# A change to a kernel

A Trainium2 kernel in Tile for eight cores. Each change is traced through the code before it is run; then its result is given, and at the end why.

## The inputs

From the reference program:

~~~python
kernel_name = 'mk_prb_d1_jaxref_r4_ee1492'
~~~

The reference program's inputs, by name, type and shape, before any split over the cores:

~~~text
L0_attn_x: bfloat16 [8, 1024, 256]
L0_attn_W1: bfloat16 [256, 1024]
L0_attn_b1: bfloat16 [1024]
L0_attn_W2: bfloat16 [256, 256]
L0_attn_b2: bfloat16 [256]
L0_attn_gamma: bfloat16 [256]
L0_attn_beta: bfloat16 [256]
L0_ffn_ln1_g: bfloat16 [256]
L0_ffn_ln1_b: bfloat16 [256]
L0_ffn_w1: bfloat16 [1024, 256]
L0_ffn_b1: bfloat16 [1024]
L0_ffn_ln2_g: bfloat16 [1024]
L0_ffn_ln2_b: bfloat16 [1024]
L0_ffn_w2: bfloat16 [256, 1024]
L0_ffn_b2: bfloat16 [256]
~~~

## The kernel

This version passes the check below. Parts that the changes do not touch are left out, as marked.

~~~python
import concourse.tile as tile
import concourse.bass as bass
from concourse import mybir
from concourse.masks import make_identity
F32 = mybir.dt.float32
BF = mybir.dt.bfloat16
I32 = mybir.dt.int32
ALU = mybir.AluOpType
ACTF = mybir.ActivationFunctionType
AX = mybir.AxisListType
EPS = 1e-5
GROUP = [list(range(8))]
# ... lines 13 to 18 left out
def _kernel(tc, ins, outs):
    nc = tc.nc
    P = 128
    x_d = ins["L0_attn_x"]
    out_v = outs[0].rearrange("r (p j) d -> p r (j d)", p=P)
    with (
        tc.tile_pool(name="cst", bufs=1) as cst,
        tc.tile_pool(name="wrk", bufs=4) as wrk,
        tc.tile_pool(name="big", bufs=1) as big,
        tc.tile_pool(name="att", bufs=4) as attp,
        tc.tile_pool(name="evr", bufs=2) as evp,
        tc.tile_pool(name="psu", bufs=2, space=bass.MemoryType.PSUM) as psu,
        tc.tile_pool(name="psa", bufs=1, space=bass.MemoryType.PSUM) as psa,
        tc.tile_pool(name="psm", bufs=1, space=bass.MemoryType.PSUM) as psm,
    ):
        def misc(shape, dt=F32):
            return psm.tile(shape, dt, name="misc")
        x_sb = cst.tile([P, 8, 256], BF, name="x_sb")
# ... lines 37 to 46 left out
        def vload(eng, nm):
            n = ins[nm].shape[0] // P
            eng.dma_start(out=vecs[vo[nm]:vo[nm] + n, :], in_=ins[nm].rearrange("(a b) -> a b", b=P))
        nc.sync.dma_start(out=x_sb[:, 0:2, :], in_=xv[:, 0:2, :])
        nc.scalar.dma_start(out=x_sb[:, 2:4, :], in_=xv[:, 2:4, :])
# ... lines 52 to 60 left out
        nc.sync.dma_start(out=x_sb[:, 4:8, :], in_=xv[:, 4:8, :])
# ... lines 62 to 68 left out
        W2_sb = cst.tile([P, 2, 256], BF, name="W2_sb")
        nc.sync.dma_start(out=W2_sb[:], in_=ins["L0_attn_W2"].rearrange("(c p) d -> p c d", p=P))
# ... lines 71 to 75 left out
        nc.vector.memset(epst[:], EPS)
        nc.scalar.activation(dum[:], epst[:], ACTF.Sqrt, scale=1.0)
        pidx = cst.tile([P, 1], I32, name="pidx")
        nc.gpsimd.iota(pidx[:], pattern=[[0, 1]], base=0, channel_multiplier=1)
        mhalf = cst.tile([P, 8], F32, name="mhalf")
        nc.gpsimd.memset(mhalf[:], -0.5)
        ident = cst.tile([P, P], BF, name="ident")
        make_identity(nc, ident[:])
# ... lines 84 to 86 left out
        warm = misc([P, 512])
# ... lines 88 to 94 left out
        c1024 = cst.tile([P, P], BF, name="c1024")
        cmean = cst.tile([P, P], F32, name="cmean")
        def vzero(lo, hi):
            nc.gpsimd.memset(vpad[:, lo:hi, :].rearrange("p a b -> p (a b)").bitcast(F32), 0.0)
        def late_consts():
            nc.vector.tensor_scalar(pbit[:], pidx[:], 27, 31, op0=ALU.logical_shift_left, op1=ALU.logical_shift_right)
            nc.vector.tensor_copy(masks[:, 1:2], pbit[:])
            nc.vector.tensor_scalar(masks[:, 0:1], masks[:, 1:2], -1.0, 1.0, op0=ALU.mult, op1=ALU.add)
# ... lines 103 to 105 left out
        def later_consts():
            vzero(4, 8)
            nc.gpsimd.memset(c256[:], 1.0 / 256)
            nc.gpsimd.memset(c1024[:], 1.0 / 1024)
# ... lines 110 to 115 left out
        xn = cst.tile([P, 8, 256], BF, name="xn")
        xnT = cst.tile([P, 4, 2, 256], BF, name="xnT")
# ... lines 118 to 121 left out
        def ln_stat(j):
            st = wrk.tile([P, 6], F32, name="bst")
            nc.vector.bn_stats(st[:], x_sb[:, j, :])
            nc.vector.bn_aggr(mv[:, j, :], st[:])
        def ln_r(j0, nj):
            ve = wrk.tile([P, 4], F32, name="ve")
            nc.gpsimd.tensor_scalar(ve[:, 0:nj], mv[:, j0:j0 + nj, 1], EPS, None, op0=ALU.add)
            nc.gpsimd.tensor_tensor(r1[:, j0:j0 + nj], ve[:, 0:nj], mhalf[:, 0:nj], op=ALU.pow)
        def ln_x(j):
            nc.vector.tensor_scalar(xn[:, j, :], x_sb[:, j, :], mv[:, j, 0:1], r1[:, j:j + 1],
                                    op0=ALU.subtract, op1=ALU.mult)
        def ln_r_act(j0, nj):
            sd = wrk.tile([P, 2], F32, name="sd")
            nc.scalar.activation(sd[:], mv[:, j0:j0 + nj, 1], ACTF.Sqrt, bias=epst[:], scale=1.0)
            return sd
        def bn(j):
            st = wrk.tile([P, 6], F32, name="bst")
            nc.vector.bn_stats(st[:], x_sb[:, j, :])
            return st
        def agg(j, st):
            nc.vector.bn_aggr(mv[:, j, :], st[:])
        st0 = bn(0)
        st1 = bn(1)
        agg(0, st0)
        agg(1, st1)
        sd01 = ln_r_act(0, 2)
        nc.scalar.activation(dum[:], epst[:], ACTF.Silu, scale=1.0)
        st2 = bn(2)
        nc.vector.reciprocal(r1[:, 0:2], sd01[:])
        tpb = misc([P, 8], BF)
        nc.tensor.transpose(tpb[:], b1r[:], ident[0:8, 0:8])
        ln_x(0)
        ln_x(1)
        nc.vector.tensor_copy(b1T[:], tpb[:])
        def tp_pair(jj, tp):
            for j in (2 * jj, 2 * jj + 1):
                for c in range(2):
                    o = (2 * c + j % 2) * P
                    nc.tensor.transpose(tp[:, o:o + P], xn[:, j, c * P:(c + 1) * P], ident[:])
        def tp_evac(jj, tp):
            nc.vector.tensor_copy(xnT[:, jj, :, :].rearrange("p c t -> p (c t)"), tp)
        tp0 = psa.tile([P, 1024], BF, name="av")
        tp_pair(0, tp0)
        tp_evac(0, tp0[:, 0:512])
        st3 = bn(3)
        agg(2, st2)
        agg(3, st3)
        ln_r(2, 2)
        later_consts()
        qT = cst.tile([P, 2, 1024], BF, name="qT")
        kT = cst.tile([P, 2, 1024], BF, name="kT")
        km = cst.tile([P, 2, 2, 1024], BF, name="km")
        uT = cst.tile([P, 2, 1024], BF, name="uT")
        PROJ = {"q": (qT, 512), "k": (kT, 768), "u": (uT, 0)}
        def proj_mm(o, nm, c, t0, n):
            base = PROJ[nm][1]
            for kc in range(2):
                rhs = xnT[:, t0 // 256, kc, :] if n == 256 else xnT[:, t0 // 256:t0 // 256 + 2, kc, :]
                nc.tensor.matmul(o[:, 0:n], lhsT=W1_sb[:, kc, base + c * P: base + (c + 1) * P], rhs=rhs,
                                 start=kc == 0, stop=kc == 1)
        def proj_evac(src, nm, c, t0, n):
            dst, base = PROJ[nm]
            nc.scalar.activation(dst[:, c, t0:t0 + n], src, ACTF.Silu, bias=b1T[:, base // P + c:base // P + c + 1], scale=1.0)
            if nm == "k":
                for par in range(2):
                    nc.vector.tensor_scalar(km[:, c, par, t0:t0 + n], kT[:, c, t0:t0 + n],
                                            masks[:, par:par + 1], None, op0=ALU.mult)
        def v_bank(pt, j0):
            for i in range(2):
                o = pt[:, i * 256:(i + 1) * 256]
                for kc in range(2):
                    nc.tensor.matmul(o, lhsT=xnT[:, j0 // 2, kc, i * P:(i + 1) * P], rhs=W1_sb[:, kc, 256:512],
                                     start=kc == 0, stop=False)
                nc.tensor.matmul(o, lhsT=ones_bf[:, 0:P], rhs=bv_pad[:], start=False, stop=True)
        def v_evac(pt, j0):
            src = pt.rearrange("p (b h e) -> p b h e", b=2, e=16)
            dst = vpad[:, j0:j0 + 2, :].rearrange("p j (h f) -> p j h f", f=144)[:, :, :, 0:16]
            nc.scalar.activation(dst, src, ACTF.Silu, scale=1.0)
        def proj_unit(*items):
            st = {}
            def S():
                pt = st["pt"] = psu.tile([P, 3, 512], F32, name="u")
                for bank, it in enumerate(items):
                    if it[0] == "v":
                        v_bank(pt[:, bank, :], it[1])
                    else:
                        proj_mm(pt[:, bank, :], *it)
            def A():
                pt = st["pt"]
                i = 0
                while i < len(items):
                    it = items[i]
                    if it[0] == "v":
                        v_evac(pt[:, i, :], it[1])
                        i += 1
                    else:
                        nm, c, t0, n = it
                        k = i + 1
                        while k < len(items) and items[k][0:3] == (nm, c, t0 + n):
                            n += items[k][3]
# ... lines 222 to 228 stand in the diff
        xc = cst.tile([P, 8, 256], F32, name="xc")
        hT = cst.tile([P, 2, 1024], BF, name="hT")
        gT = cst.tile([P, 8, 1024], BF, name="gT")
        F_sb = cst.tile([P, 8, 258], F32, name="F_sb")
        wt1 = cst.tile([P, 8, 256], BF, name="wt1")
        wt2 = cst.tile([P, 2, 1024], BF, name="wt2")
        wg2 = w1_sb
        wga = cst.tile([P, 2, 256], BF, name="wga")
        cv = cst.tile([P, 256], F32, name="cv")
        ghs = cst.tile([P, 4], F32, name="ghs")
        rs = [cst.tile([P, 4], F32, name="rs%d" % i) for i in range(2)]
        thr = cst.tile([P, 4], F32, name="thr")
        def rowsum(w, i, hh):
            nc.vector.tensor_reduce(rs[i][:, hh:hh + 1], w[:, hh * 512:(hh + 1) * 512], axis=AX.X, op=ALU.add,
                                    apply_absolute_value=True)
        def mean_scale(i):
            pm = misc([P, 4])
            nc.tensor.matmul(pm[:], lhsT=cmean[:], rhs=rs[i][:], start=True, stop=True)
            nc.vector.tensor_reduce(s12[:, i:i + 1], pm[:], axis=AX.X, op=ALU.add)
            nc.vector.tensor_scalar(s12[:, i:i + 1], s12[:, i:i + 1], EPS, None, op0=ALU.max)
            nc.vector.tensor_scalar(thr[:, 2 * i:2 * i + 1], s12[:, i:i + 1], 0.5, None, op0=ALU.mult)
            nc.vector.tensor_scalar(thr[:, 2 * i + 1:2 * i + 2], s12[:, i:i + 1], -0.5, None, op0=ALU.mult)
        def ternary(dst, w, i, hh):
            sl = slice(hh * 512, (hh + 1) * 512)
            neg = wrk.tile([P, 512], BF, name="neg")
            nc.vector.tensor_scalar(neg[:], w[:, sl], thr[:, 2 * i + 1:2 * i + 2], None, op0=ALU.is_lt)
            nc.vector.scalar_tensor_tensor(dst[:, sl], w[:, sl], thr[:, 2 * i:2 * i + 1], neg[:],
                                           op0=ALU.is_gt, op1=ALU.subtract)
        def xn2_tile(j):
            t = wrk.tile([P, 256], BF, name="xn2")
            nc.vector.tensor_scalar(t[:], x_sb[:, j, :], mv[:, j, 0:1], r12[:, j:j + 1],
                                    op0=ALU.subtract, op1=ALU.mult)
            return t
        queue = []
        w1f = w1_sb[:].rearrange("p c d -> p (c d)")
        w2f = w2_sb[:].rearrange("p c h -> p (c h)")
        wt1f = wt1[:].rearrange("p c d -> p (c d)")
        wt2f = wt2[:].rearrange("p c h -> p (c h)")
# ... lines 267 to 297 stand in the diff
            nc.vector.tensor_copy(vT[:], tpv[:])
            for c in range(2):
                nc.gpsimd.tensor_scalar(bb[:, c, :], ones_bf[:, 0:P], vcol("L0_attn_beta", c), None, op0=ALU.mult)
            for hc in range(8):
                nc.gpsimd.tensor_scalar(bb[:, 2 + hc, :], ones_bf[:, 0:P], vcol("L0_ffn_ln2_b", hc), None, op0=ALU.mult)
        def second_norm():
            vv = wrk.tile([P, 8], F32, name="vv")
            nc.gpsimd.tensor_mul(vv[:], r1[:], r1[:])
            nc.gpsimd.tensor_mul(vv[:], vv[:], mv[:, :, 1])
            nc.gpsimd.tensor_scalar(vv[:], vv[:], EPS, None, op0=ALU.add)
            nc.gpsimd.tensor_tensor(vv[:], vv[:], mhalf[:], op=ALU.pow)
            nc.gpsimd.tensor_mul(r12[:], r1[:], vv[:])
        def scale1():
            mean_scale(0)
            for k in range(2):
                nm = ("L0_ffn_ln1_g", "L0_ffn_ln1_b")[k]
# ... lines 314 to 338 stand in the diff
        def wga_make():
            for c in range(2):
                nc.vector.tensor_scalar(wga[:, c, :], W2_sb[:, c, :], vcol("L0_attn_gamma", c), None, op0=ALU.mult)
            nc.vector.tensor_add(cv[:], b2_bc[:, 0, :], b2_bc[:, 1, :])
        def W2c_make():
            cm = misc([P, 256])
            for c in range(2):
                nc.tensor.matmul(cm[:], lhsT=c256[:], rhs=wga[:, c, :], start=c == 0, stop=c == 1)
            cms = big.tile([P, 256], F32, name="cms")
            nc.vector.tensor_copy(cms[:], cm[:])
            for c in range(2):
                nc.gpsimd.tensor_sub(W2c[:, c, 0:256], wga[:, c, :], cms[:])
        def W2f_make():
# ... lines 352 to 438 stand in the diff
            def part(j, hh):
                if hh == 0:
                    pf[j] = misc([P, 258])
                    gj = gT[:, :, j * P:(j + 1) * P]
                    pf[j, 1] = attp.tile([P, 8, P], BF, name="gsq", bufs=2)
                    nc.vector.tensor_mul(pf[j, 1][:], gj, gj)
                for hc in range(4 * hh, 4 * hh + 4):
                    nc.tensor.matmul(pf[j][:, 0:257], lhsT=gT[:, hc, j * P:(j + 1) * P], rhs=W2f[:, hc, :],
                                     start=hc == 0, stop=hc == 7)
            def sums(j):
                part(j, 1)
                for hc in range(8):
                    nc.tensor.matmul(pf[j][:, 257:258], lhsT=pf[j, 1][:, hc, :], rhs=ones_bf[:, 0:1],
                                     start=hc == 0, stop=hc == 7)
                nc.vector.tensor_copy(F_sb[:, j, :], pf[j][:])
            def factor(j0):
                sl = slice(j0, j0 + 4)
                rr = wrk.tile([P, 4], F32, name="rr")
                rsqrt_from(rr[:], F_sb[:, sl, 256], F_sb[:, sl, 257], 1024, EPS, 4)
                nc.gpsimd.tensor_mul(rF[:, sl], rr[:], s12[:, 1:2].to_broadcast([P, 4]))
            def fold(j):
                nc.vector.scalar_tensor_tensor(xc[:, j, :], F_sb[:, j, 0:256], rF[:, j:j + 1], xc[:, j, :],
# ... lines 461 to 468 stand in the diff
                    for jj in range(4):
                        add(0, 396, fold, jj)
            for jj in range(4, 8):
                add(0, 396, fold, jj)
        zT = cst.tile([P, 2, 1024], BF, name="zT")
        zsq = cst.tile([P, 2, 1024], BF, name="zsq")
        Y_sb = F_sb
        rY = cst.tile([P, 8], F32, name="rY")
        yo = xn
        def y_matmul(py, q0, m, part=None):
            lo = q0 % P
            hi = lo + m
            for c in range(2):
                if part is None or part == c:
                    nc.tensor.matmul(py[lo:hi, 0:257], lhsT=zT[:, c, q0:q0 + m], rhs=W2c[:, c, :], start=c == 0, stop=c == 1)
        def q_matmul(py, q0, m):
            lo = q0 % P
            hi = lo + m
            for c in range(2):
                nc.tensor.matmul(py[lo:hi, 257:258], lhsT=zsq[:, c, q0:q0 + m], rhs=ones_bf[:, 0:1],
                                 start=c == 0, stop=c == 1)
        def bg_out(q0, n):
            m = min(n, P)
            lo = q0 % P
            hi = lo + m
            j0, nj = q0 // P, (n + P - 1) // P
            def ymul(j):
                py = misc([P, 258])
                y_matmul(py, j * P + lo, m)
                q_matmul(py, j * P + lo, m)
                nc.vector.tensor_copy(Y_sb[lo:hi, j, :], py[lo:hi, :])
            def factor():
                sl = slice(j0, j0 + nj)
                rsqrt_from(rY[lo:hi, sl], Y_sb[lo:hi, sl, 256], Y_sb[lo:hi, sl, 257], 256, EPS * 2.0 ** 20, nj, lo=lo, hi=hi)
            def fin(j):
                nc.vector.scalar_tensor_tensor(yo[lo:hi, j, :], Y_sb[lo:hi, j, 0:256], rY[lo:hi, j:j + 1], xc[lo:hi, j, :],
                                               op0=ALU.mult, op1=ALU.add)
            for j in range(j0, j0 + nj):
                add(800, 333, ymul, j)
            add(0, 300, factor)
            gap()
            for j in range(j0, j0 + nj):
                add(0, 396, fin, j)
                if nj == 1 or (j - j0) % 2 == 1:
                    add(0, 0, gather, j - min(1, nj - 1), min(2, nj), lo, hi)
        tail = {}
        def tail_pre(q0, m):
            py = tail["py"] = misc([P, 258])
            y_matmul(py, q0, m, 0)
        def tail_out(q0, m):
# ... lines 519 to 526 stand in the diff
        def gather(j0, nj, lo, hi):
            ev = evp.tile([P, 8, nj * 256], BF, name="ev%d_%d" % (nj, lo), bufs=nj)
            src = yo[lo:hi, j0:j0 + nj, :].rearrange("p j d -> p (j d)")
            with tc.collective(replica_groups=GROUP, shared_outs=[ev[lo:hi]], sems=1) as cc:
                (recv,) = cc.sems
                cc.remote_dma_broadcast_einops(ev[lo:hi], src, remote_sem=recv, repeat="R p f -> S p R f")
                cc.wait_inc(recv, 16, acquire=[ev[lo:hi]])
            nc.sync.dma_start(out=out_v[lo:hi, :, j0 * 256:(j0 + nj) * 256], in_=ev[lo:hi])
        def att_unit(blocks):
            st = {}
            def S():
                ut = st["ut"] = psu.tile([P, 3, 512], F32, name="u")
                for ki in range(max(512 // b["n"] for b in blocks)):
                    for i, b in enumerate(blocks):
                        n = b["n"]
                        if ki >= 512 // n:
                            continue
                        c, g, par = b["c"], b["g"], b["par"]
                        kt = b["kt0"] + ki
                        nc.tensor.matmul(ut[:, i, ki * n:(ki + 1) * n],
                                         lhsT=km[32 * g:32 * g + 32, c, par, kt * P:(kt + 1) * P],
                                         rhs=qT[32 * g:32 * g + 32, c, b["q0"]:b["q0"] + n],
                                         start=True, stop=True)
            def A():
                nb = len(blocks)
                at = st["at"] = attp.tile([P, 3, 512], BF, name="at")
                nc.scalar.activation(at[:, 0:nb, :].rearrange("p a b -> p (a b)"),
                                     st["ut"][:, 0:nb, :].rearrange("p a b -> p (a b)"), ACTF.Silu, scale=1.0)
            def V(part, tiled):
                at = st["at"]
                s0 = blocks[0]["sec"]
                mine = [(i, b) for i, b in enumerate(blocks) if (b["sec"] is s0) == (part == 0)]
                if not mine:
                    return
                sec = mine[0][1]["sec"]
                if sec["av"] is None:
                    sec["av"] = psa.tile([P, 512], F32, name="av")
                    tiled = False
                n = sec["n"]
                nk = 512 // n
                order = [(ki, i, b) for ki in range(nk) for i, b in mine]
                for ki, i, b in order:
                    hh = 2 * b["g"] + b["par"]
                    base = b["c"] * 1152 + hh * P
                    lo, hi = (32 * b["g"], 32 * b["g"] + 32) if tiled and sec["left"] > 1 else (0, P)
                    nc.tensor.matmul(sec["av"][lo:hi, 0:n], lhsT=vpad[:, b["kt0"] + ki, base + lo:base + hi],
                                     rhs=at[:, i, ki * n:(ki + 1) * n],
                                     start=sec["left"] == 64, stop=sec["left"] == 1)
# ... lines 575 to 581 stand in the diff
            if pend:
                units.append(att_unit(list(pend)))
                pend.clear()
        def section(q0, n, c, specials=None, last=False):
            nk = 512 // n
            def done(sec):
                nc.vector.tensor_mul(zT[:, c, q0:q0 + n], sec["av"][:, 0:n], uT[:, c, q0:q0 + n])
                nc.vector.tensor_mul(zsq[:, c, q0:q0 + n], zT[:, c, q0:q0 + n], zT[:, c, q0:q0 + n])
                if c == 1:
                    if last:
                        tail_out(q0, n)
                    else:
                        bg_out(q0, n)
            sec = {"av": None, "left": 64, "done": done, "n": n}
            cnt = 0
            for ktg in range(8 // nk):
                for par in range(2):
# ... lines 599 to 605 stand in the diff
                            flush()
# ... lines 607 to 647 stand in the diff
        section(896, 64, 0)
        section(896, 64, 1)
        section(960, 64, 0)
        section(960, 64, 1, last=True)
# ... lines 652 to 683 stand in the diff
~~~

## The check

Each version is built for the chip and then run in the instruction-level simulator with its race detector on. The run must end, and the outputs must be finite and agree with the reference within bounds. A version can fail by a data race, a semaphore race, a deadlock, NaN or inf, wrong values, a read of memory that it has not written, or a refusal by the build. The simulator fills memory that was never written with NaN and refuses most reads of bytes that still belong to an earlier tile. Tile gives a tile its slot at its first write; tiles of one tag take their slots in the order in which the code first writes them, while other ready work may be reordered; a deadlock over slots is found when the kernel is built.

## Change 1, to the kernel above

~~~diff
--- before.py
+++ after.py
@@ -222,7 +222,15 @@
                             k += 1
                         proj_evac(pt[:, i:k, :].rearrange("p a b -> p (a b)")[:, 0:n], nm, c, t0, n)
                         i = k
-            return (S, A, None, True)
+            runs = []
+            for it in items:
+                if it[0] != "v" and runs and runs[-1][0] != "v" and it[0:3] == (runs[-1][0], runs[-1][1], runs[-1][2] + runs[-1][3]):
+                    runs[-1] = runs[-1][0:3] + (runs[-1][3] + it[3],)
+                else:
+                    runs.append(it)
+            return dict(S=S, A=A, V=None, att=False,
+                        s=110 + sum(790 if it[0] == "v" else it[3] * 1.03 for it in items),
+                        a=sum(480 if it[0] == "v" else 145 + it[3] / 1.2 for it in runs))
         s12 = cst.tile([P, 4], F32, name="s12")
         wq1 = cst.tile([P, 2, 1024], BF, name="wq1")
         wq2 = cst.tile([P, 8, 256], BF, name="wq2")
@@ -267,31 +275,37 @@
         xn2 = {}
         bb = big.tile([P, 10, P], BF, name="bb")
         def add(pe, dve, fn, *args):
-            queue.append((pe, dve, fn, args))
+            queue.append((pe * 0.515 + 130 if pe else 0, dve, fn, args))
         def gap():
-            add(0, 9999, lambda: None)
-        def step_bg(busy):
+            add(0, -1, None)
+        late = {"pe": 0.0, "dve": 0.0}
+        def step_bg(room, span, before):
             pe = dve = cnt = 0
             while queue:
                 p, d, fn, args = queue[0]
-                if p and (busy or cnt):
+                if d < 0:
+                    if cnt == 0:
+                        queue.pop(0)
                     break
-                if cnt and dve + d > 1150:
+                if p and (cnt or p > room or late["dve"] > before + 200):
+                    break
+                if cnt and late["dve"] + dve + d > span + 200:
+                    break
+                if not cnt and not p and late["dve"] > span:
                     break
                 queue.pop(0)
                 fn(*args)
                 pe += p
                 dve += d
                 cnt += 1
+            late["dve"] = max(0.0, late["dve"] + dve - span)
             return pe
         def xnT_half1():
-            tp = misc([P, 2, 512], BF)
-            for j in range(4, 8):
-                for c in range(2):
-                    o = (2 * c + j % 2) * P
-                    nc.tensor.transpose(tp[:, j // 2 - 2, o:o + P], xn[:, j, c * P:(c + 1) * P], ident[:])
-            for qq in range(2):
-                nc.vector.tensor_copy(xnT[:, 2 + qq, :, :].rearrange("p c t -> p (c t)"), tp[:, qq, :])
+            tp = misc([P, 1024], BF)
+            for jj in (2, 3):
+                tp_pair(jj, tp[:, (jj - 2) * 512:(jj - 1) * 512])
+            for jj in (2, 3):
+                tp_evac(jj, tp[:, (jj - 2) * 512:(jj - 1) * 512])
         def vecs_T():
             tpv = misc([P, off], BF)
             nc.tensor.transpose(tpv[:], vecs[:], ident[0:off, 0:off])
@@ -314,25 +328,23 @@
                 nc.vector.tensor_scalar(ghs[:, 2 * k:2 * k + 2], vT[:, vo[nm]:vo[nm] + 2], s12[:, 0:1], None, op0=ALU.mult)
         def hT_norm(j):
             xn2[j] = xn2_tile(j)
-        def hT_make(gidx):
-            tp = misc([P, 2, 512], BF)
+        def hT_make(gidx, c):
+            tp = misc([P, 512], BF)
             for jj in range(4):
+                nc.tensor.transpose(tp[:, jj * P:(jj + 1) * P], xn2[4 * gidx + jj][:, c * P:(c + 1) * P], ident[:])
+            nc.vector.tensor_scalar(hT[:, c, gidx * 512:(gidx + 1) * 512], tp[:],
+                                    ghs[:, c:c + 1], ghs[:, 2 + c:3 + c], op0=ALU.mult, op1=ALU.add)
+        def wq1_make(c, hh):
+            tp = misc([P, 512], BF)
+            for i in range(4):
+                nc.tensor.transpose(tp[:, i * P:(i + 1) * P], wt1[:, 4 * hh + i, c * P:(c + 1) * P], ident[:])
+            nc.vector.tensor_copy(wq1[:, c, hh * 512:(hh + 1) * 512], tp[:])
+        def wq2_make(hq):
+            tp = misc([P, 2, 256], BF)
+            for i in range(2):
                 for c in range(2):
-                    nc.tensor.transpose(tp[:, c, jj * P:(jj + 1) * P], xn2[4 * gidx + jj][:, c * P:(c + 1) * P], ident[:])
-            for c in range(2):
-                nc.vector.tensor_scalar(hT[:, c, gidx * 512:(gidx + 1) * 512], tp[:, c, :],
-                                        ghs[:, c:c + 1], ghs[:, 2 + c:3 + c], op0=ALU.mult, op1=ALU.add)
-        def wq1_make(c):
-            tp = misc([P, 1024], BF)
-            for hc in range(8):
-                nc.tensor.transpose(tp[:, hc * P:(hc + 1) * P], wt1[:, hc, c * P:(c + 1) * P], ident[:])
-            nc.vector.tensor_copy(wq1[:, c, :], tp[:])
-        def wq2_make(hq):
-            tp = misc([P, 4, 256], BF)
-            for i in range(4):
-                for c in range(2):
-                    nc.tensor.transpose(tp[:, i, c * P:(c + 1) * P], wt2[:, c, (4 * hq + i) * P:(4 * hq + i + 1) * P], ident[:])
-            nc.vector.tensor_copy(wq2[:, 4 * hq:4 * hq + 4, :], tp[:])
+                    nc.tensor.transpose(tp[:, i, c * P:(c + 1) * P], wt2[:, c, (2 * hq + i) * P:(2 * hq + i + 1) * P], ident[:])
+            nc.vector.tensor_copy(wq2[:, 2 * hq:2 * hq + 2, :], tp[:])
         def wg2_make(h0):
             for hc in range(h0, h0 + 4):
                 nc.vector.tensor_scalar(wg2[:, hc, :], wq2[:, hc, :], vcol("L0_ffn_ln2_g", hc), None, op0=ALU.mult)
@@ -352,87 +364,78 @@
             cm = misc([P, 256])
             for hc in range(8):
                 nc.tensor.matmul(cm[:], lhsT=c1024[:], rhs=wg2[:, hc, :], start=hc == 0, stop=hc == 7)
-            cms = big.tile([P, 256], F32, name="cms2")
-            nc.vector.tensor_copy(cms[:], cm[:])
-            xn2["cms"] = cms
+            xn2["cms"] = big.tile([P, 256], F32, name="cms2")
+            nc.vector.tensor_copy(xn2["cms"][:], cm[:])
         def W2f_sub(h0):
             nc.vector.tensor_sub(W2f[:, h0:h0 + 4, 0:256], wg2[:, h0:h0 + 4, :],
                                  xn2["cms"][:].rearrange("p (a d) -> p a d", a=1).to_broadcast([P, 4, 256]))
         def cv_a():
-            pa = xn2["pa"] = misc([P, 2, 256])
+            pa = misc([P, 256])
             for c in range(2):
-                nc.tensor.matmul(pa[:, 0, :], lhsT=bb[:, c, :], rhs=W2_sb[:, c, :], start=c == 0, stop=c == 1)
+                nc.tensor.matmul(pa[:], lhsT=bb[:, c, :], rhs=W2_sb[:, c, :], start=c == 0, stop=c == 1)
+            nc.vector.tensor_add(cv[:], cv[:], pa[:])
+        def cv_b():
+            pa = misc([P, 256])
             for hc in range(8):
-                nc.tensor.matmul(pa[:, 1, :], lhsT=bb[:, 2 + hc, :], rhs=wq2[:, hc, :], start=hc == 0, stop=hc == 7)
-            nc.vector.tensor_add(cv[:], cv[:], pa[:, 0, :])
-            nc.vector.scalar_tensor_tensor(cv[:], pa[:, 1, :], s12[:, 1:2], cv[:], op0=ALU.mult, op1=ALU.add)
+                nc.tensor.matmul(pa[:], lhsT=bb[:, 2 + hc, :], rhs=wq2[:, hc, :], start=hc == 0, stop=hc == 7)
+            nc.vector.scalar_tensor_tensor(cv[:], pa[:], s12[:, 1:2], cv[:], op0=ALU.mult, op1=ALU.add)
             for j in range(8):
                 nc.gpsimd.tensor_add(xc[:, j, :], x_sb[:, j, :], cv[:])
         def stat2(j):
             ln_stat(j)
             ln_stat(j + 1)
-            if j == 6:
-                ln_r(4, 4)
+            ln_r(j, 2)
         def xnT_q1():
-            tp = misc([P, 1024], BF)
+            tp = psa.tile([P, 1024], BF, name="av")
             tp_pair(1, tp)
             tp_evac(1, tp[:, 0:512])
-        add(0, 1000, stat2, 4)
-        add(0, 1000, stat2, 6)
-        add(0, 1000, rowsum, w1f, 0, 0)
+        add(0, 900, stat2, 4)
+        add(0, 900, stat2, 6)
         for j in range(4, 8):
             add(0, 256, ln_x, j)
+        add(1024, 662, xnT_half1)
         add(0, 1, second_norm)
-        add(1024, 662, xnT_half1)
-        add(0, 602, rowsum, w1f, 0, 1)
-        add(0, 602, rowsum, w1f, 0, 2)
-        add(0, 602, rowsum, w1f, 0, 3)
+        for hh in range(4):
+            add(0, 602, rowsum, w1f, 0, hh)
         add(40, 106, vecs_T)
         add(512, 800, scale1)
         for hh in range(4):
             add(0, 800, ternary, wt1f, w1f, 0, hh)
-            if hh >= 1:
-                add(0, 256, hT_norm, hh - 1)
-        add(0, 256, hT_norm, 3)
-        add(1024, 662, hT_make, 0)
-        add(0, 256, hT_norm, 4)
-        add(0, 256, hT_norm, 5)
-        add(1024, 600, wq1_make, 0)
-        add(0, 256, hT_norm, 6)
-        add(0, 256, hT_norm, 7)
-        add(1024, 600, wq1_make, 1)
-        add(1024, 662, hT_make, 1)
+        for j in range(4):
+            add(0, 256, hT_norm, j)
+        for hh in range(2):
+            add(512, 331, wq1_make, 0, hh)
+        for c in range(2):
+            add(512, 452, hT_make, 0, c)
+        for j in range(4, 8):
+            add(0, 256, hT_norm, j)
+        for hh in range(2):
+            add(512, 331, wq1_make, 1, hh)
+        for c in range(2):
+            add(512, 452, hT_make, 1, c)
         for hh in range(4):
             add(0, 602, rowsum, w2f, 1, hh)
         add(512, 600, mean_scale, 1)
         for hh in range(4):
             add(0, 800, ternary, wt2f, w2f, 1, hh)
         add(0, 700, wga_make)
-        add(1024, 600, wq2_make, 0)
-        add(1024, 600, wq2_make, 1)
+        for hq in range(4):
+            add(512, 331, wq2_make, hq)
         add(512, 333, W2c_make)
         add(0, 520, wg2_make, 0)
         add(0, 520, wg2_make, 4)
         add(2048, 333, W2f_make)
         add(0, 1100, W2f_sub, 0)
         add(0, 1100, W2f_sub, 4)
-        add(2560, 800, cv_a)
-        def rsqrt_from(dst, S, Q, n, eps, cnt, lo=0, hi=128, last=False):
+        add(512, 335, cv_a)
+        add(2048, 396, cv_b)
+        def rsqrt_from(dst, S, Q, n, eps, cnt, lo=0, hi=128):
             m2 = wrk.tile([P, cnt], F32, name="m2%d" % cnt)
-            if last:
-                nc.scalar.activation(m2[lo:hi], S, ACTF.Square, scale=1.0 / n)
-            else:
-                nc.vector.scalar_tensor_tensor(m2[lo:hi], S, 1.0 / (n * n), S, op0=ALU.mult, op1=ALU.mult)
+            nc.vector.scalar_tensor_tensor(m2[lo:hi], S, 1.0 / (n * n), S, op0=ALU.mult, op1=ALU.mult)
             var = wrk.tile([P, cnt], F32, name="var%d" % cnt)
             nc.vector.scalar_tensor_tensor(var[lo:hi], Q, 1.0 / n, m2[lo:hi], op0=ALU.mult, op1=ALU.subtract)
-            eng = nc.vector if last else nc.gpsimd
-            eng.tensor_scalar(var[lo:hi], var[lo:hi], 0.0, eps, op0=ALU.max, op1=ALU.add)
-            if last:
-                sd = wrk.tile([P, 1], F32, name="sdt")
-                nc.scalar.activation(sd[lo:hi], var[lo:hi], ACTF.Sqrt, scale=1.0)
-                nc.vector.reciprocal(dst, sd[lo:hi])
-            else:
-                nc.gpsimd.tensor_tensor(dst, var[lo:hi], mhalf[lo:hi, 0:cnt], op=ALU.pow)
+            nc.gpsimd.tensor_scalar(var[lo:hi], var[lo:hi], 0.0, eps, op0=ALU.max, op1=ALU.add)
+            nc.gpsimd.tensor_tensor(dst, var[lo:hi], mhalf[lo:hi, 0:cnt], op=ALU.pow)
         rF = cst.tile([P, 8], F32, name="rF")
         def bg_ffn():
             pf = {}
@@ -461,8 +464,7 @@
                                                op0=ALU.mult, op1=ALU.add)
             for j in range(8):
                 add(1028, 600, part, j, 0)
-                add(1036, 333, sums, j)
-                gap()
+                add(1400, 333, sums, j)
                 if j % 4 == 3:
                     add(0, 300, factor, j - 3)
                 if j == 5:
@@ -519,8 +521,16 @@
             j, lo, hi = q0 // P, q0 % P, q0 % P + m
             py = tail["py"]
             y_matmul(py, q0, m, 1)
+            m2 = wrk.tile([P, 1], F32, name="m2t")
+            nc.scalar.activation(m2[lo:hi], py[lo:hi, 256:257], ACTF.Square, scale=1.0 / 256)
             q_matmul(py, q0, m)
-            rsqrt_from(rY[lo:hi, j:j + 1], py[lo:hi, 256:257], py[lo:hi, 257:258], 256, EPS * 2.0 ** 20, 1, lo=lo, hi=hi, last=True)
+            var = wrk.tile([P, 1], F32, name="vart")
+            nm2 = wrk.tile([P, 1], F32, name="nm2t")
+            nc.vector.tensor_scalar(nm2[lo:hi], m2[lo:hi], -1.0, EPS * 2.0 ** 20, op0=ALU.mult, op1=ALU.add)
+            nc.vector.scalar_tensor_tensor(var[lo:hi], py[lo:hi, 257:258], 1.0 / 256, m2[lo:hi], op0=ALU.mult, op1=ALU.max)
+            sd = wrk.tile([P, 1], F32, name="sdt")
+            nc.scalar.activation(sd[lo:hi], var[lo:hi], ACTF.Sqrt, bias=nm2[lo:hi], scale=1.0)
+            nc.vector.reciprocal(rY[lo:hi, j:j + 1], sd[lo:hi])
             nc.vector.scalar_tensor_tensor(yo[lo:hi, j, :], py[lo:hi, 0:256], rY[lo:hi, j:j + 1], xc[lo:hi, j, :],
                                            op0=ALU.mult, op1=ALU.add)
             gather(j, 1, lo, hi)
@@ -575,7 +585,7 @@
                     sec["left"] -= 1
                 if sec["left"] == 0:
                     sec["done"](sec)
-            return (S, A, V)
+            return dict(S=S, A=A, V=V, att=True, s=375, a=51 + 427 * len(blocks), nb=len(blocks), n=blocks[-1]["n"])
         pend = []
         units = []
         def flush():
@@ -599,7 +609,10 @@
                     for g in range(4):
                         if specials and cnt in specials:
                             for sp in specials[cnt]:
-                                units.append(sp)
+                                if sp == "flush":
+                                    flush()
+                                else:
+                                    units.append(sp)
                         pend.append(dict(c=c, g=g, par=par, kt0=ktg * nk, q0=q0, n=n, sec=sec))
                         cnt += 1
                         if len(pend) == 3:
@@ -607,41 +620,48 @@
         def gelu_units():
             blks = [(hc, hf) for hf in range(2) for hc in range(8)]
             us = []
-            for i0 in range(0, 16, 3):
-                bs = blks[i0:i0 + 3]
-                def mk(bs):
+            i0 = 0
+            for k in range(8):
+                pool, nb = ((psu, 3), (psm, 1), (psu, 3), (psa, 1))[k % 4]
+                bs = blks[i0:i0 + nb]
+                i0 += nb
+                def mk(bs, pool):
                     st = {}
                     def S():
-                        pt = st["pt"] = psu.tile([P, 3, 512], F32, name="u")
+                        if pool is psu:
+                            st["pt"] = psu.tile([P, 3, 512], F32, name="u")
+                        else:
+                            st["pt"] = pool.tile([P, 1, 512], F32, name="misc" if pool is psm else "av")
                         for i, (hc, hf) in enumerate(bs):
                             for kc in range(2):
-                                nc.tensor.matmul(pt[:, i, :], lhsT=wq1[:, kc, hc * P:(hc + 1) * P],
+                                nc.tensor.matmul(st["pt"][:, i, :], lhsT=wq1[:, kc, hc * P:(hc + 1) * P],
                                                  rhs=hT[:, kc, hf * 512:(hf + 1) * 512], start=kc == 0, stop=kc == 1)
                     def A():
                         for i, (hc, hf) in enumerate(bs):
                             g = gT[:, hc, hf * 512:(hf + 1) * 512]
                             nc.scalar.activation(g, st["pt"][:, i, :], ACTF.Gelu, bias=vcol("L0_ffn_b1", hc), scale=1.0)
-                    return (S, A, None, True)
-                us.append(mk(bs))
+                    return dict(S=S, A=A, V=None, att=False, s=110 + 526 * len(bs), a=571 * len(bs), gelu=True)
+                us.append(mk(bs, pool))
             def start_ffn(part, tiled):
                 if part == 0:
                     bg_ffn()
-            us[-1] = (us[-1][0], us[-1][1], start_ffn, True)
-            return us
+            us[-1]["V"] = start_ffn
+            return ["flush"] + us
         section(0, 256, 0, {
             6: [proj_unit(("k", 0, 256, 256), ("v", 2))],
-            15: [proj_unit(("k", 0, 512, 512), ("v", 4))],
-            21: [proj_unit(("v", 6), ("u", 0, 0, 512))],
-            27: [proj_unit(("q", 0, 256, 512), ("q", 0, 768, 256))],
+            8: ["flush"],
+            14: [proj_unit(("k", 0, 512, 512), ("v", 4))],
+            16: ["flush"],
+            19: [proj_unit(("v", 6), ("u", 0, 0, 512))],
+            25: [proj_unit(("q", 0, 256, 512), ("q", 0, 768, 256))],
         })
         section(256, 512, 0, {
             10: [proj_unit(("k", 1, 0, 512), ("k", 1, 512, 512))],
             22: [proj_unit(("q", 1, 0, 512), ("q", 1, 512, 512))],
             34: [proj_unit(("u", 0, 512, 512), ("u", 1, 0, 512))],
             46: [proj_unit(("u", 1, 512, 512))],
-            58: gelu_units(),
         })
-        section(0, 256, 1)
+        section(0, 256, 1, {0: gelu_units()})
         section(256, 512, 1)
         section(768, 128, 0)
         section(768, 128, 1)
@@ -652,32 +672,47 @@
         flush()
         tpk = psu.tile([P, 3, 512], F32, name="u")
         proj_mm(tpk[:, 0, :], "k", 0, 0, 256)
+        tpq = psu.tile([P, 3, 512], F32, name="u")
+        proj_mm(tpq[:, 0, :], "q", 0, 0, 256)
         proj_evac(tpk[:, 0, 0:256], "k", 0, 0, 256)
-        proj_mm(tpk[:, 1, :], "q", 0, 0, 256)
-        proj_evac(tpk[:, 1, 0:256], "q", 0, 0, 256)
+        proj_evac(tpq[:, 0, 0:256], "q", 0, 0, 256)
         for j in range(2, 4):
             ln_x(j)
         vm = misc([P, 512])
         v_bank(vm, 0)
         v_evac(vm[:], 0)
-        units[0][0]()
+        units[0]["S"]()
         xnT_q1()
         n = len(units)
         for i in range(n):
-            units[i][1]()
-            if i + 1 < n:
-                units[i + 1][0]()
-            busy = i + 1 < n and len(units[i + 1]) > 3
-            cost = step_bg(busy)
-            tiled = busy or cost >= 300 or i >= n - 3
-            if i >= 2 and units[i - 2][2]:
-                units[i - 2][2](1, tiled)
-            if i >= 1 and units[i - 1][2]:
-                units[i - 1][2](0, tiled)
+            u = units[i]
+            nxt = units[i + 1] if i + 1 < n else None
+            nn = units[i + 2] if i + 2 < n else None
+            u["A"]()
+            if nxt:
+                nxt["S"]()
+            before = late["pe"] + (nxt["s"] if nxt else 0)
+            room = u["a"] - before
+            if nxt and nn:
+                room += max(0.0, nxt["a"] - nn["s"] - 250)
+            vs = []
+            vt = vf = 0
+            for k, part in ((i - 2, 1), (i - 1, 0)):
+                if k >= 0 and units[k]["V"]:
+                    vs.append((units[k]["V"], part))
+                    if units[k]["att"] and part == 0:
+                        vt += 372
+                        vf += 100 + 300 * units[k]["nb"]
+            gelu = u.get("gelu") or (nxt and nxt.get("gelu"))
+            pe = step_bg(-1 if gelu else room - vt, u["a"], before)
+            full = i < n - 3 and pe < 250 and (nxt is None or nxt["att"]) and pe + vf <= room
+            for V, part in vs:
+                V(part, not full)
+            late["pe"] = max(0.0, before + pe + (vf if full else vt) - u["a"])
         nc.scalar.activation(dum[:], epst[:], ACTF.Sqrt, scale=1.0)
         while queue:
-            step_bg(False)
+            step_bg(1e9, 1e9, 1e9)
         tail_pre(960, 64)
-        units[-2][2](1, True)
-        units[-1][2](0, True)
-        units[-1][2](1, True)
+        units[-2]["V"](1, True)
+        units[-1]["V"](0, False)
+        units[-1]["V"](1, False)
~~~

### Trace

**1. The diff, hunk by hunk.**
- `proj_unit` returns a dict with costs `s`, `a`; no buffers.
- `add`/`gap`/`step_bg`: a new rule for taking background items.
- `xnT_half1`: one `misc` tile, [P,1024] BF (2 KiB, one bank).
- `hT_make`, `wq1_make`, `wq2_make`: split into half-size pieces with one `misc` tile each.
- `cv_a` is split into `cv_a`/`cv_b`; `stat2` calls `ln_r(j, 2)`; `xnT_q1` moves to tag `av`; the queue is reordered; `rsqrt_from` loses `last`.
- `bg_ffn` loses `gap()`; `tail_out` gets its own variance arithmetic with tags `m2t`, `nm2t`, `vart`.
- `att_unit` returns a dict; "flush" specials are added; gelu units rotate over `u`, `misc`, `u`, `av`; proj and gelu units move.
- Driver: `tpq` is a second `u` tile, with a new loop and tail.

**2. Unit order.** Section (0,256,0) has 4·2·4 = 32 blocks. u0 = b0-2, u1 = b3-5, u2 = proj(k256, v2), u3 = b6,7 (flush at 8), u4 = b8-10, u5 = b11-13, u6 = proj(k512, v4), u7 = b14,15, u8 = b16-18, u9 = proj(v6, u), u10, u11, u12 = proj q. b8 needs `km` columns 256 onward; u2's A comes two units before u4's S. b16 needs columns 512 onward; u6's A precedes u8's S. `vpad` 4,5 come from u6's A, and V of u8 runs at iteration 9. The first reads follow the writes.

**3. Does u6's S read `xnT[:, 2:4]` before `xnT_half1` is issued?** `nxt["S"]()` for u6 runs at iteration 5, ahead of that iteration's `step_bg`, so the item must leave the queue by iteration 4. Costs: three blocks a = 1332, two 905, u2 a = 838 and s = 1164, `xnT_half1` p = 1024·0.515+130 = 657.
- i=0: `stat2` 4 is taken (900); a second gives 1800 > 1532, break.
- i=1: `stat2` 6, `ln_x` 4, `ln_x` 5 (1412); `late["dve"]` = 80; `late["pe"]` = 1164+372−1332 = 204.
- i=2: `ln_x` 6, 7; `xnT_half1` meets `p and (cnt ...`, break. `late["pe"]` = 579+372−838 ≈ 112.
- i=3: before = 487, room = 418 + (1332−375−250) = 1125; u2 has no V, so vt = 0. 657 ≤ 1125 and `late["dve"]` = 0: taken.

It is issued two iterations early, after all four `ln_x`, and both its evacuations precede u6's reads.

**4. Are `hT`, `wq1`, `vT` written before gelu0's S?** Continuing: i=4 and i=5 take two `rowsum` each. At i=6 the allowance is about 117 < 151 for `vecs_T`; i=7 takes it. At i=8 the next unit is proj and `scale1` (394) does not fit. At i=9 room ≈ 917 less 372 = 545: taken. Four `ternary` go at about i=10-13, then norms and eight PE pieces, the pieces at one per iteration, since `p and (cnt ...` breaks on a second. An ordinary iteration has room 1664−372 = 1292, ample for 394. The list empties through `hT_make(1,1)` near i=22-26. Gelu0 follows 96 blocks and seven proj units, around index 40. The margin is over ten iterations.

**5. Split pieces.** `hT_make(g,c)`: 4·128 = 512 columns into `hT[:, c, 512g:...]`; for g=0,1 and c=0,1 all is covered. `wq1_make(c,hh)`: `wt1` index 4hh+i, output columns 512hh onward. `wq2_make(hq)`: chunks 2hq, 2hq+1 for hq=0..3, all eight. `xn2` has four slots: norms 0-3, both readers of group 0, then norms 4-7; no tile is wanted while its slot is held. The layout in `tp_pair` is o = (2c+j%2)·128, as `xnT` expects. Even, unit-step 2-byte transposes that start on a 4-byte boundary, as here, land at their own addresses, as the Trainium skill's PSUM page states.

**6. The shared single slots, `misc` and `av`.** Gelu blocks: 3+1+3+1+3+1+3+1 = 16. Can a background tile land between gelu1's S and its A? In gelu iterations room is −1, so every item with p breaks; the p = 0 items (`rowsum`, `ternary`, `wga_make`, `wg2_make`, `W2f_sub` among them) allocate no `misc`. Each earlier `misc` tile is evacuated in its own function, except `warm`, which nothing reads.

For `av`: "flush" closes the last block unit of section (256,512,0). Its V(0) runs at iteration gelu0 and `done` reads the accumulator there; gelu3's S is issued at iteration gelu2. Gelu7's S follows gelu3's A, and the next section's first V follows gelu7's A. No first write waits on a release that comes later in program order. Before the loop, `xnT_q1` takes `av` after `tp0`'s evacuation and ahead of any V.

**7. PSUM space and `u`.** 2·3 + 1 + 1 = 8 banks, unchanged. `tpk` and `tpq` hold both `u` slots; both evacuations precede `units[0]["S"]()`.

**8. FFN background.** `pf[j]` stays open from `part` to `sums`. FIFO order puts `sums` next, and gelu units are over because `start_ffn` runs one iteration after gelu7's A. Y_sb aliases F_sb, but `bg_out` is queued after `bg_ffn`, so folds come first. `cv_a` follows `wga_make`, which writes `cv`; `cv_b` fills `xc` before any fold.

**9. Accumulation with `tiled` / full.** The first V of a section sets `tiled = False`, so start covers 128 rows; later calls choose 32 rows or 128. The extra rows multiply zeros in `vpad`, so both give the same sum. The fills are partly on lines left out; `vzero(4, 8)` is visible.

**10. Tail.** After the gelu flush there are 160 blocks, so the last unit has one block and the last three hold seven of section (960,64,1). Section (960,64,0) ends as part 0 of unit n−4, at iteration n−3, so `zT[:, 0, 960:]` exists for `tail_pre`. The drain ends, since with limits 1e9 each call pops at least one item, gaps included.

In `tail_out`, Square reads column 256 between two PE writes to the bank; Tile orders same-bank pairs of two engines. `q_matmul`'s start clears bits, not data, and y is complete by then. Arithmetic: max(Q/256, m2) + (eps − m2) = max(Q/256 − m2, 0) + eps, equal to the former expression. Operands: one PSUM input per VectorE instruction, partitions 64-127 throughout, and an fp32 [64,1] bias. The new tags are a few hundred bytes per partition.

**11. Names.** No caller still passes `last` to `rsqrt_from`; `units[...]` is indexed by key everywhere; `late` is defined ahead of use; `gap` entries carry `None`, and `d < 0` breaks before `fn`.

**12. Weighing.** No fault was met. The riskiest new access is u6's read of `xnT[:, 2:4]`, closed by iteration i=3, where `p > room` is 657 > 1125, false. Next is gelu on `misc` and `av`, closed by `step_bg(-1 if gelu else room - vt, ...)` and the flush. The forecast is a pass, with remaining doubt on unseen lines.

Verdict before the run: it passes the check (chance of passing: 87 in 100).

### Result

The version passed the check.

## Why change 1 passed

A near version deadlocked:

~~~text
concourse.bass_interp.DeadlockException: Deadlock detected!
Tile misc_925 (needed by I-926, InstMatmult from kernel.py::643) is waiting for a slot of tag 'misc' (without tag= or offset=, a tile's tag is its name) of pool 'psm' (bufs=1); all of that tag's slots are held by misc_895.
If the tiles on a line above must be live at the same time, raise bufs= for their tag or give some of them another tag.
Core 0, ins I-927, InstMatmult from kernel.py::643 deadlocked waiting for instruction I-926, InstMatmult from kernel.py::643 to start in instruction I-927
[cut]
~~~

From that version to this one (the hunks that bear on the fault; 3 others are left out):

~~~diff
--- before.py
+++ after.py
@@ -359,30 +361,25 @@
             for c in range(2):
                 nc.gpsimd.tensor_sub(W2c[:, c, 0:256], wga[:, c, :], cms[:])
-        def W2f_make(hh):
-            if hh == 0:
-                xn2["cm"] = misc([P, 256])
-            for hc in range(4 * hh, 4 * hh + 4):
-                nc.tensor.matmul(xn2["cm"][:], lhsT=c1024[:], rhs=wg2[:, hc, :], start=hc == 0, stop=hc == 7)
-            if hh == 1:
-                xn2["cms"] = big.tile([P, 256], F32, name="cms2")
-                nc.vector.tensor_copy(xn2["cms"][:], xn2["cm"][:])
+        def W2f_make():
+            cm = misc([P, 256])
+            for hc in range(8):
+                nc.tensor.matmul(cm[:], lhsT=c1024[:], rhs=wg2[:, hc, :], start=hc == 0, stop=hc == 7)
+            xn2["cms"] = big.tile([P, 256], F32, name="cms2")
+            nc.vector.tensor_copy(xn2["cms"][:], cm[:])
         def W2f_sub(h0):
             nc.vector.tensor_sub(W2f[:, h0:h0 + 4, 0:256], wg2[:, h0:h0 + 4, :],
                                  xn2["cms"][:].rearrange("p (a d) -> p a d", a=1).to_broadcast([P, 4, 256]))
-        def cv_a(part):
-            if part == 0:
-                xn2["pa"] = misc([P, 2, 256])
-            pa = xn2["pa"]
-            if part == 0:
-                for c in range(2):
-                    nc.tensor.matmul(pa[:, 0, :], lhsT=bb[:, c, :], rhs=W2_sb[:, c, :], start=c == 0, stop=c == 1)
-            else:
-                for hc in range(4 * part - 4, 4 * part):
-                    nc.tensor.matmul(pa[:, 1, :], lhsT=bb[:, 2 + hc, :], rhs=wq2[:, hc, :], start=hc == 0, stop=hc == 7)
-            if part == 2:
-                nc.vector.tensor_add(cv[:], cv[:], pa[:, 0, :])
-                nc.vector.scalar_tensor_tensor(cv[:], pa[:, 1, :], s12[:, 1:2], cv[:], op0=ALU.mult, op1=ALU.add)
-                for j in range(8):
-                    nc.gpsimd.tensor_add(xc[:, j, :], x_sb[:, j, :], cv[:])
+        def cv_a():
+            pa = misc([P, 256])
+            for c in range(2):
+                nc.tensor.matmul(pa[:], lhsT=bb[:, c, :], rhs=W2_sb[:, c, :], start=c == 0, stop=c == 1)
+            nc.vector.tensor_add(cv[:], cv[:], pa[:])
+        def cv_b():
+            pa = misc([P, 256])
+            for hc in range(8):
+                nc.tensor.matmul(pa[:], lhsT=bb[:, 2 + hc, :], rhs=wq2[:, hc, :], start=hc == 0, stop=hc == 7)
+            nc.vector.scalar_tensor_tensor(cv[:], pa[:], s12[:, 1:2], cv[:], op0=ALU.mult, op1=ALU.add)
+            for j in range(8):
+                nc.gpsimd.tensor_add(xc[:, j, :], x_sb[:, j, :], cv[:])
         def stat2(j):
             ln_stat(j)
@@ -429,11 +425,9 @@
         add(0, 520, wg2_make, 0)
         add(0, 520, wg2_make, 4)
-        add(1024, 0, W2f_make, 0)
-        add(1024, 333, W2f_make, 1)
+        add(2048, 333, W2f_make)
         add(0, 1100, W2f_sub, 0)
         add(0, 1100, W2f_sub, 4)
-        add(512, 0, cv_a, 0)
-        add(1024, 0, cv_a, 1)
-        add(1024, 800, cv_a, 2)
+        add(512, 335, cv_a)
+        add(2048, 396, cv_b)
         def rsqrt_from(dst, S, Q, n, eps, cnt, lo=0, hi=128):
             m2 = wrk.tile([P, cnt], F32, name="m2%d" % cnt)
~~~

The place most easily broken is tag `misc`, with `bufs=1`, which now also holds a gelu tile. `step_bg(-1 if gelu else room - vt, ...)` stops every PE item while the current or next unit is gelu. That is safe only if no `misc` tile is open when gelu begins. Here `W2f_make`, `cv_a` and `cv_b` each take their tile, finish the matmuls and read the result in one call, so the slot is free. `part`/`sums` still span two items, but `start_ffn` queues them only after the last gelu unit's A.

The near version kept tiles open between items: `xn2["cm"]` over two `W2f_make` items, `xn2["pa"]` over three `cv_a` items. If gelu arrives in between, the closing item is barred by room -1, and the gelu matmul waits for a slot whose release stands behind it. In the message, a matmul needs misc_925 while misc_895 holds the slot; counting through the diff, the matmul named is gelu's. The message does not say what misc_895 is; in the printed code every other `misc` tile of an item queued before gelu is read in the call that takes it, which leaves `xn2["cm"]` or `xn2["pa"]`.

The rule comes from the code and the message: a single-slot tile must be released by work that does not stand behind the tag's next first write.

On a chip. No chip run of this version is shown, and a pass in the simulator leaves that open.

The trace in hindsight. The forecast was right. Step 6 decided it: it asks whether a background tile can land between a gelu unit's S and A, and notes "Each earlier `misc` tile is evacuated in its own function", which is the property the near version lacked. Step 8 covers the tile left open between queue items, `pf[j]`. One count is false: step 4 puts seven proj units before gelu0, but the specials at 6, 14, 19 and 25 of the first section and at 10, 22, 34 and 46 of the second make eight, so gelu0 is unit 41; its margin of over ten iterations still holds. The figures of steps 3 and 4 (1332, 905, 838, 1164, 657, 1125, 545) agree with the code to within one, the last being nearer 544, and so do the 160 blocks of step 10. Step 12 ranked the `xnT` read above the shared slots, though it was the latter that broke in the near run. Step 9 rested partly on `vpad` fills that are left out; the pass settles that doubt for the simulator's check only.

To carry over. When a single-slot PSUM tag gains a new user, and a scheduler bars some queue items around it, check that no tile of that tag is opened in one queue item and closed in a later, barred one.
